# A change to a kernel

A Trainium2 kernel in raw Bass. Each change is traced through the code before it is run; then its result is given, and at the end why.

## The inputs

From the reference program:

~~~python
kernel_name = 'mk_audio_tower_d1_tok_audfeat512_r4_428c8b'
~~~

The reference program's inputs, by name, type and shape:

~~~text
x: float32 [16, 512, 128]
L0_tok_W0: float32 [128, 1024]
L0_tok_b0: float32 [128]
L0_tok_pos0: float32 [1, 127, 128]
L0_tok_W1: float32 [128, 2048]
L0_tok_b1: float32 [128]
L0_tok_pos1: float32 [1, 63, 128]
L0_tok_W2: float32 [128, 4096]
L0_tok_b2: float32 [128]
L0_tok_pos2: float32 [1, 31, 128]
L0_tok_scale_emb: float32 [3, 128]
L0_attn_w_qkv: float32 [384, 128]
L0_attn_w_agg: float32 [128, 128]
L0_attn_b_agg: float32 [128]
L0_ffn_expert_weights: float32 [1024, 2]
L0_ffn_expert_indices: int32 [1024, 2]
L0_ffn_w1: float32 [8, 128, 512]
L0_ffn_w2: float32 [8, 512, 128]
~~~

## The kernel

This version passes the check below. Parts that the changes do not touch are left out, as marked.

~~~python
from contextlib import ExitStack
import concourse.bass as bass
from concourse import mybir
F32 = mybir.dt.float32
F32R = mybir.dt.float32r
I32 = mybir.dt.int32
U32 = mybir.dt.uint32
ALU = mybir.AluOpType
ACT = mybir.ActivationFunctionType
AX_X = mybir.AxisListType.X
P = 128
BATCH, CTX = 16, 512
# ... lines 13 to 43 left out
ROUND_TILES = (3, 3, 3, 3, 3, 3, 3, 2)
ROUNDS = len(ROUND_TILES)
ROUND = max(ROUND_TILES)
TILES_BEFORE = [sum(ROUND_TILES[:n]) for n in range(ROUNDS + 1)]
# ... lines 48 to 60 left out
LATE_Z = 9
# ... lines 62 to 109 left out
def build(nc, x0, x1, wt, pos, bias, wqkv, wagg, bagg, consts, ew, ei, w1, w2, z0, out):
    with ExitStack() as ctx:
# ... lines 112 to 125 left out
        hb = sb("hb", [P, 4, 2, P])
# ... lines 127 to 165 left out
        zs = sb("zs", [P, ROUND, ROW])
# ... lines 167 to 201 left out
        w1_now = sb("w1_now", [P, ROUND, FFN])
        w2_now = sb("w2_now", [P, ROUND, FC, P])
        hidT = sb("hidT", [P, ROUND, FC, P])
        zsT = sb("zsT", [P, ROUND, P])
        y_sb = sb("y_sb", [P, 2, ROUND, P])
# ... lines 207 to 236 left out
        eps_added, rstd_ready, hb_ready = sem("eps_added"), sem("rstd_ready"), sem("hb_ready")
# ... lines 238 to 248 left out
        agg_done, h1_ready = sem("agg_done"), sem("h1_ready")
# ... lines 250 to 265 left out
        def _(sp):
# ... lines 267 to 321 left out
            for c in range(BATCH + 1):
# ... lines 323 to 329 left out
                if 0 <= n < ROUNDS - 2:
# ... lines 331 to 341 left out
        def _(pool):
# ... lines 343 to 361 left out
            def keep_h(b):
                pool.wait_ge(z_ready, b * 2 + 2)
                if b > 3:
                    pool.wait_ge(h1_ready, b - 3)
                g.tensor_tensor(hb[:, b % 4], h_sb[:], bagg_sb[:].unsqueeze(1).to_broadcast([P, 2, P]),
                                ALU.add).then_inc(hb_ready, 1)
            def ffn_rstd(b):
                pool.wait_ge(mv2_ready, 2 * b + 2)
                g.tensor_tensor(var_eps2[:], mv2[:, :, 1], eps_t[:], ALU.add).then_inc(eps2_added, 1)
                pool.wait_ge(eps2_added, b + 1)
                g.tensor_tensor(rstd2[:], var_eps2[:], mhalf_t[:], ALU.pow).then_inc(rstd2_ready, 1)
            def two_rows(b):
                pool.wait_ge(z2_ready, 2 * b + 2)
                if b == 0:
                    pool.wait_ge(routed, 1)
                    pool.wait_ge(z_cleared, 16)
                    pool.wait_ge(pairs_ready, 1)
                z = z2[:, b % 2]
                g.tensor_copy(z[:, :, 1, 0:P], z[:, :, 0, 0:P]).then_inc(z2_twice, 1)
                ids = ids_t[:].rearrange("p (t b) k -> p t b k", t=2)
                g.tensor_copy(z[:, :, :, ID], ids[:, :, b, :]).then_inc(z2_twice, 1)
                weights = ew_sb[:].rearrange("p (t b) k -> p t b k", t=2)
                g.tensor_copy(z[:, :, :, WEIGHT], weights[:, :, b, :]).then_inc(z2_twice, 1)
                pool.wait_ge(z2_twice, 3 * b + 3)
            def scatter(b, t, k):
                n, col = ffn_rows(b, t), table(b, t) * TOP_K + k
                g.indirect_dma_start(
                    z_dram, bass.IndirectOffsetOnAxis(ap=slot_u[0:n, col:col + 1], axis=0),
                    z2[0:n, b % 2, t, k, :], None).then_inc(scattered[b % 2], 16)
            def first_scores(b, blk):
                pool.wait_ge(s1_done, 2 * b + blk + 1)
            def second_scores(b, blk):
                pool.wait_ge(s2_done, 2 * b + blk + 1)
            def scatter_y(n, i):
                if not (0 <= n < ROUNDS and i < ROUND_TILES[n]):
                    return
                if n == ROUNDS - 1:
                    pool.wait_ge(y_last, i + 1)
                else:
                    pool.wait_ge(y_ready, TILES_BEFORE[n] + i + 1)
                if i == 0:
                    pool.wait_ge(idx_ready, n + 1)
                if i:
                    pool.wait_ge(y_out[n % 2], 16 * (sum(ROUND_TILES[n % 2:n:2]) + i))
                elif n:
                    pool.wait_ge(y_out[(n - 1) % 2], 16 * sum(ROUND_TILES[(n - 1) % 2:n:2]))
                else:
                    pool.wait_ge(first_stored, 32 * FFN_B)
                at = TILES_BEFORE[n] + i
                g.indirect_dma_start(rows, bass.IndirectOffsetOnAxis(ap=idx_u[:, at:at + 1], axis=0),
                                     y_sb[:, n % 2, i, :], None, compute_op=ALU.add).then_inc(y_out[n % 2], 16)
            def fetch_w1(n, lo, hi):
                if not 0 <= n < ROUNDS:
                    return
                for i in range(lo, min(hi, ROUND_TILES[n])):
                    e = pool.value_load(te_i[0:1, TILES_BEFORE[n] + i:TILES_BEFORE[n] + i + 1],
                                        min_val=0, max_val=EXPERTS - 1)
                    if n:
                        pool.wait_ge(hid_done, TILES_BEFORE[n - 1] + i + 1)
                    g.tensor_copy(w1_now[:, i, :],
                                  w1_sb[:, bass.ds(e, 1), :].rearrange("p a f -> p (a f)")).then_inc(w1_ready, 1)
            def fetch_w2(n):
                if not 0 <= n < ROUNDS:
                    return
                for i in range(ROUND_TILES[n]):
                    e = pool.value_load(te_i[0:1, TILES_BEFORE[n] + i:TILES_BEFORE[n] + i + 1],
                                        min_val=0, max_val=EXPERTS - 1)
                    if n:
                        pool.wait_ge(y_done, n)
                    g.tensor_copy(w2_now[:, i].rearrange("p c d -> p (c d)"),
                                  w2_sb[:, bass.ds(e, 1), :, :].rearrange("p a c d -> p (a c d)")).then_inc(w2_ready, 1)
            for c in range(-2, BATCH):
                n, b = c - E0, c - 2
                if n == 0:
                    pool.wait_ge(w1_in, 16)
                    pool.wait_ge(tok_done, len(UNITS))
                    fetch_w1(0, 0, ROUND)
                paced = c < BATCH - 1
                if 0 <= b - 1 < FFN_B - 1:
                    first_scores(c, 0)
# ... lines 442 to 448 stand in the diff
                        first_scores(c, 1)
                    scatter(b, 0, 0)
                    if paced:
                        second_scores(c, 0)
                    scatter(b, 0, 1)
                    if b == FFN_B - 1:
                        scatter(b, 1, 0)
                if 0 < n <= ROUNDS and paced:
# ... lines 457 to 463 stand in the diff
                if c + 2 < BATCH:
                    stage1(c + 2)
# ... lines 466 to 478 stand in the diff
                if 0 <= c - 1 < FFN_B:
                    ffn_rstd(c - 1)
        @block.scalar
        def _(act):
            s = nc.scalar
            def h_copy(b):
                act.wait_ge(h_turned, b + 1)
                if b:
                    act.wait_ge(hb_ready, b)
                    act.wait_ge(z_ready, 2 * b)
                s.copy(h_sb[:], m_ps[:, 1, 0:2 * P].rearrange("p (t d) -> p t d", t=2)).then_inc(h_ready, 1)
            def zT_copy(b):
                act.wait_ge(z_turned, b + 1)
                s.copy(zT[:], m_ps[:, 2, 0:N]).then_inc(zT_ready, 1)
            def q_high(b):
                if b in DOUBLED:
                    act.wait_ge(q_d_ready, 2 * (b - DOUBLED[0]) + 2)
                else:
                    act.wait_ge(q_done, b + 1)
                s.copy(q_hi[:, b % 2, :, 0:N], q_src(b)).then_inc(q_hi_ready, 1)
            def k_high(b):
                act.wait_ge(k_done, b + 1)
                s.activation(k_a[:, b % 2, :, 0:N], m_ps[:, 1, 0:2 * N].rearrange("p (u n) -> p u n", u=2),
                             ACT.Copy, scale=c_sb[:, C_SGN:C_SGN + 1]).then_inc(k_hi_ready, 1)
            def exps(b, blk):
                n = TILE_N[blk]
                act.wait_ge(s2_done, 2 * b + blk + 1)
                for f in range(2):
                    s.activation(probs[0:n, blk, 2 * f:2 * f + 2].rearrange("p t u n -> p t (u n)"),
                                 s_ps[0:n, 2 * f:2 * f + 2, 0:2 * NE], ACT.Exp,
                                 scale=DH ** -0.5).then_inc(probs_ready, 1)
            def half_nmaxT_copy(b):
                act.wait_ge(max_placed, b + 1)
                s.copy(nmaxT[0:64], e_ps[0:64, 0:NE]).then_inc(max_half, 1)
            def o_raw_copy(b):
                act.wait_ge(pv_done, b + 1)
                if b:
                    act.wait_ge(o_tok_ready, b)
                s.copy(o_raw[:].rearrange("p r j i -> p r (j i)")[:, :, 0:N],
                       m_ps[:, 0, 0:2 * N].rearrange("p (r n) -> p r n", r=2)).then_inc(o_raw_ready, 1)
            def late_v_copy(b):
                act.wait_ge(v_done, b + 1)
                s.copy(v_aug[:, b % 2, :, :, 0:DH],
                       m_ps[:, 0, 0:2 * P].rearrange("p (t h d) -> p t h d", t=2, h=HEADS)).then_inc(v_ready, 1)
            def weigh_y(n):
                if not 0 <= n < ROUNDS - 1:
                    return
                act.wait_ge(y_done, n + 1)
                if n >= 2:
                    act.wait_ge(y_out[n % 2], 16 * sum(ROUND_TILES[n % 2:n:2]))
                act.wait_ge(slot_w_ready, n + 1)
                for i in range(ROUND_TILES[n]):
                    at = TILES_BEFORE[n] + i
                    s.activation(y_sb[:, n % 2, i, :], e_ps[:, i * P:(i + 1) * P], ACT.Copy,
                                 scale=slot_w[:, at:at + 1]).then_inc(y_ready, 1)
            def late_zsT_copy(n):
                if not 0 < n < ROUNDS:
                    return
                m = ROUND_TILES[n]
                act.wait_ge(zs_turned, n + 1)
                s.copy(zsT[:, 0:m, :].rearrange("p i s -> p (i s)"), e_ps[:, 0:m * P]).then_inc(zsT_ready, 1)
            def last_y(i):
                n, at = ROUNDS - 1, TILES_BEFORE[ROUNDS - 1] + i
                act.wait_ge(y_last_done, i + 1)
                if i == 0:
                    act.wait_ge(y_out[n % 2], 16 * sum(ROUND_TILES[n % 2:n:2]))
                    act.wait_ge(slot_w_ready, n + 1)
                s.activation(y_sb[:, n % 2, i, :], e_ps[:, i * P:(i + 1) * P], ACT.Copy,
                             scale=slot_w[:, at:at + 1]).then_inc(y_last, 1)
            def last_exps(b):
                act.wait_ge(w1_ready, N_TILES)
                for i, (banks, f, blk) in enumerate(zip(SECOND, (0, 0, 1, 1), (0, 1, 0, 1))):
                    n = TILE_N[blk]
                    if i == 2:
                        o_raw_copy(b - 1)
                    act.wait_ge(s2_done, 2 * b + i + 1)
                    s.activation(last_probs[0:n, blk, 2 * f:2 * f + 2].rearrange("p t u n -> p t (u n)"),
                                 pair_of(banks)[0:n, :, 0:2 * NE], ACT.Exp, scale=DH ** -0.5).then_inc(probs_ready, 1)
            def gelu(n, i):
                if not (0 <= n < ROUNDS and i < ROUND_TILES[n]):
# ... lines 559 to 597 left out
            for c in range(-2, BATCH):
                n = c - E0
                experts = 0 <= n < ROUNDS
# ... lines 601 to 605 left out
                if 0 <= c + 1 < LATE_Z:
# ... lines 607 to 614 left out
                if LATE_Z <= c + 1 < BATCH:
# ... lines 616 to 638 left out
                if n == ROUNDS - 1:
# ... lines 640 to 644 left out
                if n == ROUNDS - 1:
# ... lines 646 to 651 left out
        def _(dve):
# ... lines 653 to 744 left out
            def late_h_copy(b):
                dve.wait_ge(h_turned, b + 1)
                dve.wait_ge(hb_ready, b)
# ... lines 748 to 768 left out
                dve.wait_ge(k_hi_ready, b + 1)
                unit = c_sb[:, C_SEL:C_UP].rearrange("p (u n) -> p u n", u=2)[:, :, 0:1]
                v.scalar_tensor_tensor(out=k_b[:, b % 2, :, 0:N], in0=k_a[:, b % 2, :, 0:N].bitcast(F32),
                                       scalar=c_sb[:, C_UP:C_UP + 1], in1=unit.to_broadcast([P, 2, N]),
                                       op0=ALU.mult, op1=ALU.add).then_inc(k_b_ready, 1)
            def k_low(b):
                dve.wait_ge(k_hi_ready, b + 1)
                v.scalar_tensor_tensor(out=k_a[:, b % 2, :, 0:N],
                                       in0=m_ps[:, 1, 0:2 * N].rearrange("p (u n) -> p u n", u=2),
                                       scalar=c_sb[:, C_LOW:C_LOW + 1], in1=k_a[:, b % 2, :, 0:N].bitcast(F32),
                                       op0=ALU.mult, op1=ALU.add).then_inc(k_ready, 1)
            def v_copy(b):
                dve.wait_ge(v_done, b + 1)
                if b < 2:
                    dve.wait_ge(pads_set, 2)
                v.tensor_copy(v_aug[:, b % 2, :, :, 0:DH],
                              m_ps[:, 0, 0:2 * P].rearrange("p (t h d) -> p t h d", t=2, h=HEADS)).then_inc(v_ready, 1)
            def maxima(b, blk):
                n = TILE_N[blk]
                dve.wait_ge(s1_done, 2 * b + blk + 1)
                for f in range(2):
                    src = s_ps[0:n, 2 * f:2 * f + 2, 0:2 * NE].rearrange("p t (u n) -> p t u n", u=2)[:, :, :, 0:N]
                    v.tensor_reduce(nmax[0:n, blk, 2 * f:2 * f + 2, DH:DH + 2], src, AX_X, ALU.max,
                                    negate=True).then_inc(max_ready, 1)
            def last_maxima(b):
                for i, (banks, f, blk) in enumerate(zip(FIRSTS, (0, 0, 1, 1), (0, 1, 0, 1))):
                    n = TILE_N[blk]
                    dve.wait_ge(s1_done, 2 * b + i + 1)
                    src = pair_of(banks)[0:n, :, 0:2 * NE].rearrange("p t (u n) -> p t u n", u=2)[:, :, :, 0:N]
                    v.tensor_reduce(nmax[0:n, blk, 2 * f:2 * f + 2, DH:DH + 2], src, AX_X, ALU.max,
                                    negate=True).then_inc(max_ready, 1)
            def take_max(b):
                dve.wait_ge(max_placed, b + 1)
                v.scalar_tensor_tensor(out=q_lo[:, b % 2, :, 0:N], in0=q_lo[:, b % 2, :, 0:N].bitcast(F32),
                                       scalar=c_sb[:, C_UP:C_UP + 1],
                                       in1=m_ps[:, 2, 0:N].unsqueeze(1).to_broadcast([P, 2, N]),
                                       op0=ALU.mult, op1=ALU.add).then_inc(max_in, 1)
            def nmaxT_copy(b):
                dve.wait_ge(max_placed, b + 2)
                v.tensor_copy(nmaxT[64:P], e_ps[64:P, 0:NE]).then_inc(nmaxT_ready, 1)
            def turn(b):
                dve.wait_ge(o_raw_ready, b + 1)
                v.transpose(o_tok[:].rearrange("p r j i -> p (r j i)"),
                            o_raw[:].rearrange("p r j i -> p (r j i)")).then_inc(o_tok_ready, 1)
            def norm(b):
                dve.wait_ge(o_tok_ready, b + 1)
                v.reciprocal(rden[:], o_tok[:, :, :, DH]).then_inc(rden_ready, 1)
                dve.wait_ge(rden_ready, b + 1)
                v.tensor_tensor(o_sb[:].rearrange("p j r d -> p r j d"), o_tok[:, :, :, 0:DH],
                                rden[:].unsqueeze(3).to_broadcast([P, 2, NB, DH]), ALU.mult).then_inc(o_ready, 1)
                dve.wait_ge(o_ready, b + 1)
                if b:
                    dve.wait_ge(agg_done, b)
                v.transpose(o_T[:], o_sb[:].rearrange("p j r d -> p (j r d)")).then_inc(oT_ready, 1)
            def residual(b):
                dve.wait_ge(agg_done, b + 1)
                dve.wait_ge(hb_ready, b + 1)
                if b < FFN_B:
                    dst = h1k[:, b]
                else:
                    dst = h1[:, b % 2]
                    if b - 2 >= FFN_B:
                        dve.wait_ge(stored[b % 2], 32 * ((b - FFN_B) // 2))
                src = e_ps[:, 2 * P:4 * P] if b == BATCH - 2 else m_ps[:, 2, 0:2 * P]
                v.tensor_tensor(dst, src.rearrange("p (t d) -> p t d", t=2), hb[:, b % 4], ALU.add).then_inc(h1_ready, 1)
            def last_pads(b):
                dve.wait_ge(o_raw_ready, b)
                dve.wait_ge(probs_ready, 4 * b + 1)
                v.memset(m_ps[:, 0:2, N:32 * NB], 1.0).then_inc(pads_set, 1)
            def last_norm(b):
                for r in range(2):
                    dve.wait_ge(pv_done, b + 1 + r)
                    v.transpose(o_tok[:, r].rearrange("p j i -> p (j i)"), m_ps[:, r, 0:32 * NB]).then_inc(o_tok_ready, 1)
                    dve.wait_ge(o_tok_ready, b + 1 + r)
                    v.reciprocal(rden[:, r], o_tok[:, r, :, DH]).then_inc(rden_ready, 1)
                    dve.wait_ge(rden_ready, b + 1 + r)
                    v.tensor_tensor(o_sb[:, :, r, :], o_tok[:, r, :, 0:DH],
                                    rden[:, r].unsqueeze(2).to_broadcast([P, NB, DH]), ALU.mult).then_inc(o_ready, 1)
                dve.wait_ge(o_ready, b + 2)
                dve.wait_ge(agg_done, b)
# ... lines 849 to 854 stand in the diff
                    v.tensor_tensor(h1[0:n, b % 2, t, :], s_ps[0:n, t, 0:P], hb[0:n, b % 4, t, :],
                                    ALU.add).then_inc(h1_ready, 1)
            def ffn_stats(b):
                dve.wait_ge(h1_ready, b + 1)
                for t in range(2):
                    v.bn_stats(stats2[:, t, :], h1k[:, b, t, :]).then_inc(stats2_ready, 1)
                dve.wait_ge(stats2_ready, 2 * b + 2)
                for t in range(2):
                    v.bn_aggr(mv2[:, t, :], stats2[:, t, :]).then_inc(mv2_ready, 1)
            def ffn_z(b):
                dve.wait_ge(rstd2_ready, b + 1)
                if b >= 2:
                    dve.wait_ge(scattered[b % 2], 16 * TOP_K * 2 * (b // 2))
                for t in range(2):
                    v.tensor_scalar(z2[:, b % 2, t, 0, 0:P], h1k[:, b, t, :], mv2[:, t, 0:1], rstd2[:, t:t + 1],
                                    ALU.subtract, ALU.mult).then_inc(z2_ready, 1)
            def zsT_evac(n):
                if not 0 <= n < ROUNDS:
                    return
                m = ROUND_TILES[n]
                dve.wait_ge(zs_turned, n + 1)
                v.tensor_copy(zsT[:, 0:m, :].rearrange("p i s -> p (i s)"), e_ps[:, 0:m * P]).then_inc(zsT_ready, 1)
            def slots_of(n):
                if not 0 <= n < ROUNDS:
                    return
                m = ROUND_TILES[n]
                v.tensor_copy(slot_w[:, TILES_BEFORE[n]:TILES_BEFORE[n + 1]], zs[:, 0:m, WEIGHT]).then_inc(slot_w_ready, 1)
                v.tensor_scalar(idx_u[:, TILES_BEFORE[n]:TILES_BEFORE[n + 1]], zs[:, 0:m, ID], c_sb[:, C_FREE:C_FREE + 1], None,
                                ALU.min).then_inc(idx_ready, 1)
            lo_x(0)
            lo_x(1)
            lo_w(0)
            lo_w(1)
            lo_x(2)
            lo_x(3)
            lo_w(2)
            lo_w(3)
            lo_x(4)
            lo_x(5)
            lo_w(4)
            lo_w(5)
            lo_w(6)
            lo_w(7)
            prepare_comb()
            hT_evac(0)
            prepare_consts()
            route_onehot()
            hT_evac(1)
            route_ahead()
            route_tiles()
            hT_evac(2)
            for c in range(-2, BATCH + 1):
                n = c - E0
                if (c - 1, 1) in UNIT_ENDS:
                    hT_evac(UNIT_ENDS[(c - 1, 1)])
                if c == BATCH - 1:
                    last_maxima(c)
                elif 0 <= c < BATCH:
                    maxima(c, 0)
                if c == 0:
                    v_copy(0)
                    lo_x(7)
                if 0 <= c - 2 < FFN_B:
                    ffn_z(c - 2)
                if n == 0:
                    zsT_evac(0)
                    slots_of(0)
                if c + 1 >= LATE_Z and c + 1 < BATCH:
                    ln_z(c + 1)
                if 0 <= c < BATCH - 1:
                    maxima(c, 1)
                if c == BATCH:
                    last_norm(c - 1)
                    residual(c - 2)
                    last_residual(c - 1)
                    continue
                if c == BATCH - 1:
                    nmaxT_copy(c)
                elif c >= 0:
                    take_max(c)
# ... lines 935 to 965 left out
                if c + 2 < min(LATE_Z, BATCH):
# ... lines 967 to 983 left out
        def _(pe):
# ... lines 985 to 1033 left out
            def h_turn(b):
# ... lines 1035 to 1038 left out
                if 0 <= n < ROUNDS:
# ... lines 1040 to 1213 left out
            def zs_turn(n):
                if not 0 <= n < ROUNDS:
# ... lines 1216 to 1225 left out
            def hidden(n, i):
                if not (0 <= n < ROUNDS and i < ROUND_TILES[n]):
# ... lines 1228 to 1241 left out
            def down(n, lo, hi):
                if not 0 <= n < ROUNDS:
                    return
                for i in range(lo, min(hi, ROUND_TILES[n])):
                    pe.wait_ge(w2_ready, TILES_BEFORE[n] + i + 1)
                    if i == 0:
                        pe.wait_ge(hidT_ready, TILES_BEFORE[n + 1])
                        pe.wait_ge(zsT_ready, min(n + 2, ROUNDS))
                    elif n == ROUNDS - 1:
# ... lines 1251 to 1255 left out
                    if n == ROUNDS - 1:
# ... lines 1257 to 1278 left out
            def last_cycle(b):
                s1_pair(b, 0)
                s1_pair(b, 1)
                down(ROUNDS - 1, 1, ROUND)
# ... lines 1283 to 1302 left out
            for c in range(-2, BATCH):
# ... lines 1304 to 1311 left out
                if ahead1 and c + 1 < LATE_Z:
# ... lines 1313 to 1320 left out
                if ahead1 and c + 1 >= LATE_Z:
# ... lines 1322 to 1348 left out
                down(n, 0, 1 if n == ROUNDS - 1 else 2)
# ... lines 1350 to 1355 left out
                if n < ROUNDS - 1:
                    down(n, 2, ROUND)
# ... lines 1358 to 1424 left out
~~~

## The check

Each version is built for the chip and then run in the instruction-level simulator with its race detector on. The run must end, and the outputs must be finite and agree with the reference within bounds. A version can fail by a data race, a semaphore race, a deadlock, NaN or inf, wrong values, a read of memory that it has not written, or a refusal by the build. The simulator fills memory that was never written with NaN and refuses most reads of bytes that still belong to an earlier tile. The race detector takes semaphore waits and drains, with what follows from them, as order. Queue order serves between TensorE's matmuls and transposes, except in the row-tile case below; on another engine it does not order a compute instruction's write after an earlier compute instruction's read, whatever the distance. It also counts as data races, when nothing orders them, two engines on one PSUM bank and 32-partition quadrant, reads included; two matmuls from different row tiles of one tiling mode into one bank and quadrant; and two Pool instructions in which different Q7 cores both read or both write the same 16 partitions, the cores being counted from each operand's start partition. A wait on an engine's compute instruction covers its earlier compute instructions. Most reads of SBUF or PSUM bytes last written under another tensor's name are refused, padding included.

## Change 1, to the kernel above

~~~diff
--- before.py
+++ after.py
@@ -442,7 +442,14 @@
                     scatter(b - 1, 1, 1)
                 if n == 0:
                     pool.wait_ge(w2_in, 16)
+                if n > 0:
+                    fetch_w1(n, 2, ROUND)
                 fetch_w2(n)
+                if LATE_Z <= c + 1 < BATCH:
+                    keep_h(c + 1)
+                if n >= 0:
+                    fetch_w1(n + 1, 0, 1)
+                scatter_y(n - 2, 2)
                 if 0 <= b < FFN_B:
                     two_rows(b)
                     if paced:
@@ -457,7 +464,7 @@
                     first_scores(c, 1)
                 scatter_y(n - 1, 0)
                 if n >= 0:
-                    fetch_w1(n + 1, 0, 2)
+                    fetch_w1(n + 1, 1, 2)
                 if 0 < n <= ROUNDS and paced:
                     second_scores(c, 0)
                 scatter_y(n - 1, 1)
@@ -466,13 +473,8 @@
                 if b == FFN_B - 1:
                     second_scores(c, 1)
                     scatter(b, 1, 1)
-                if c + 2 < BATCH:
+                if c + 2 < LATE_Z:
                     keep_h(c + 2)
-                if n >= 0:
-                    fetch_w1(n + 1, 2, ROUND)
-                if 0 < n <= ROUNDS and paced:
-                    second_scores(c, 1)
-                scatter_y(n - 1, 2)
                 if 0 <= b < FFN_B - 1:
                     second_scores(c, 1)
                     scatter(b, 1, 0)
@@ -849,6 +851,7 @@
                 v.transpose(o_T[:], o_sb[:].rearrange("p j r d -> p (j r d)")).then_inc(oT_ready, 1)
             def last_residual(b):
                 dve.wait_ge(stored[b % 2], 32 * ((b - FFN_B) // 2))
+                dve.wait_ge(hb_ready, b + 1)
                 for t in range(2):
                     n = TILE_N[t]
                     dve.wait_ge(agg_done, b + 1 + t)
~~~

### Trace

1. The diff, in order.
 - Pool loop, head of cycle c: adds `fetch_w1(n, 2, ROUND)` for n > 0 (w1_now slot 2, `w1_ready`), `keep_h(c + 1)` for c+1 in 9..15 (h_sb, hb, `hb_ready`), `fetch_w1(n + 1, 0, 1)` (w1_now slot 0), and `scatter_y(n - 2, 2)` (y_sb, rows, `y_out`).
 - Pool, middle: `fetch_w1(n + 1, 0, 2)` becomes `(1, 2)`.
 - Pool, tail: `keep_h(c + 2)` is limited to c+2 < 9; the tail fetch, `second_scores(c, 1)` for 0 < n <= ROUNDS, and `scatter_y(n - 1, 2)` go.
 - Vector `last_residual`: adds `dve.wait_ge(hb_ready, b + 1)`.

2. The offset E0 is not printed. `down(n, 0, 1 if n == ROUNDS - 1 else 2)` stands in the PE loop, and `last_cycle` does `down(ROUNDS - 1, 1, ROUND)`. Thus round 7 starts one cycle before the last, c = 14, and E0 = 7. The last Pool cycle, c = 15, has n = 8, which also fits `0 < n <= ROUNDS`.

3. Is every `keep_h` issued once and in order? Tail: c = -2..6 gives b = 0..8. Cycle 7 gives none, since 9 < LATE_Z is false and c+1 = 8 is below LATE_Z. Head: c = 8..14 gives b = 9..15. That is sixteen increments in order, so `hb_ready` still means b+1 rows kept.

4. Does keep_h(9) touch hb or h_sb too late or too early? It waits `z_ready` >= 20 and `h1_ready` >= 6. Slot 9 % 4 = 1 was last used by batch 5, whose residual is the sixth increment. keep_h(15) waits `h1_ready` >= 12, residual 11, slot 3. The overwrite of h_sb stands behind `dve.wait_ge(hb_ready, b)` in `late_h_copy`, so batch 10 cannot land before keep_h(9) has read. The buffer order holds by counts, wherever the call stands.

5. Can the later `keep_h` close a cycle? At c = 8 Pool waits `ln_z(9)`, which the Vector loop issues in its cycle 8 after `maxima(8, 0)`. Its statistics come through `stage1(9)`, in Pool cycle 7. `late_h_copy(10)` needs `hb_ready` >= 10, hence keep_h(9), which now stands before stage1(10) in the Pool queue. If stage1(10) waits for statistics of batch 10, the chain runs forward: ln_z(9), keep_h(9), late_h_copy(10), stage1(10). Cycle 7: late_h_copy(9) needs keep_h(8), given in cycle 6. Last: keep_h(15) at c = 14 needs ln_z(15), same Vector cycle, fed by stage1(15) at c = 13. The exact place of late_h_copy and the body of stage1 are left out; printed counts form no cycle.

6. w1 tiles. At n = 0 the code fetches round 0 tiles 0..2, then (1,0) and (1,1). At n = 1 it fetches (1,2), (2,0), (2,1). At n = 6: (6,2), (7,0), (7,1). At n = 7, `range(2, min(3, 2))` is empty and round 8 returns. The increments keep the order 0,1,2 of each round, total 23 = N_TILES, reached in cycle 13, so `last_exps` waiting `w1_ready` >= N_TILES is fed.

7. Is slot 2 overwritten while PE reads? fetch (n,2) waits `hid_done` >= TILES_BEFORE[n-1] + 3; for n = 1 that is 3, the end of hidden(0,2). fetch (2,0) at n = 1 waits 3 + 1 = 4, hidden(1,0), which needs `w1_ready` for that tile, issued in cycle n = 0. hidden(1,2) needs a fetch at the head of the same cycle, before anything that waits on this cycle's PE work. The old place of that fetch was behind keep_h(c + 2), which waited for the next Vector cycle's ln_z, so the new place asks for less. This closes both the race and the hang.

8. `fetch_w2(n)` waits `y_done` >= n, from down(n-1). It now has only fetch (n,2) before it, satisfied by hidden(n-1,2), and down(n-1) follows that on PE. down(n) gets its w2 before keep_h(c + 1) is reached. No loop.

9. Scatters. Sequence for round m: tiles 0 and 1 at n = m+1, tile 2 at n = m+2, before (m+1,0). For m = 6 tile 2 falls at n = 8, c = 15, inside the loop; round 7 has two tiles, both at n = 8. Nothing is lost. Waits: (0,2) at n = 2 wants `y_out[0]` >= 16*(0+2) = 32; (1,0) wants `y_out[0]` >= 48; (6,2) wants 16*(9+2) = 176; (7,0) wants `y_out[0]` >= 192. Every accumulating DMA thus follows the full count of its forerunner, as the Trainium skill page "DMA: Bandwidth & Descriptors" demands of accumulates on shared bytes.

10. May y_sb be refilled before tile 2 goes out? `weigh_y(n)` waits `y_out[n % 2]` for all tiles of n-2: weigh_y(2) wants 48, which includes (0,2). That DMA is now at the head of Pool cycle n = 2, behind keep_h(10) and fetch (3,0). If ACT reaches weigh_y(2) it waits `y_done` >= 3, after hidden(2,0), so fetch (3,0) can pass; keep_h(10) needs ln_z(10), early in the same Vector cycle. `last_y(0)` wants `y_out[1]` >= 144, which includes (5,2), at Pool n = 7 behind keep_h(15). The same argument serves, and it is the tightest point for a hang. idx_u columns are per tile, and tile 0 already waited `idx_ready`.

11. What went with `second_scores(c, 1)`? A wait `s2_done` >= 2c+2 on Pool. For n > 0 the surviving Pool accesses include hb, w1_now, w2_now, y_sb and the stage1 buffers. The printed ones have their own waits, among them `h1_ready`, `hid_done`, `y_done`, `y_ready` and, for round 7, `y_last`. None touches the scores. stage1's own waits are not printed.

12. `last_residual(15)` reads hb slot 3 and now waits `hb_ready` >= 16, met by keep_h(15) at Pool c = 14, which depends on nothing of Vector cycle 16. The read is ordered directly, no longer through another chain. Operands are the same Pool copies and adds in SBUF, with starts unchanged, so no Q7 partition split alters and no space grows.

13. Weighing. Counts, order of increments and end cases agree for all four moved calls. The riskiest new access is the delayed `scatter_y(n - 2, 2)` reading y_sb, closed by `act.wait_ge(y_out[n % 2], 16 * sum(ROUND_TILES[n % 2:n:2]))`; next is the delayed keep_h, closed by `dve.wait_ge(hb_ready, b)`. What remains is a possible hang through unprinted placements. The forecast is a pass.

Verdict before the run: it passes the check (chance of passing: 82 in 100).

### Result

The version passed the check.

## Why change 1 passed

A near version failed with a data race:

~~~text
RaceCondition: Single-core race (core 0)
READ(hb) without proper synchronization with prior op WRITE(hb) which is Pool instruction #173, but this READ is only synchronized with Pool instructions through #172.
Prior Instruction I-1294 :  PL TensorTensor wait:S[h1_ready]>=12 out=[dt.float32@hb_set+768:[[1024, 128], [1, 256]]] in=[dt.float32@h_sb_set:[[256, 128], [1, 256]], dt.float32@bagg_sb_set:[[128, 128], [0, 2], [1, 128]]] op=AluOpType.add  update:S[hb_ready]++1
[cut]
~~~

From that version to this one:

~~~diff
--- before.py
+++ after.py
@@ -852,4 +852,5 @@
             def last_residual(b):
                 dve.wait_ge(stored[b % 2], 32 * ((b - FFN_B) // 2))
+                dve.wait_ge(hb_ready, b + 1)
                 for t in range(2):
                     n = TILE_N[t]
~~~

`last_residual(15)` is the weak place. It reads `hb[0:n, b % 4, t, :]`, slot 3, which keep_h(15) writes on Pool. The near version lacks only `dve.wait_ge(hb_ready, b + 1)` in `last_residual`.

The message names that write: `wait:S[h1_ready]>=12` is b - 3 for b = 15, and `hb_set+768` is 3 × 256, slot 3. The reader is cut off but is likely `last_residual(15)`. The read was ordered only through Pool #172, and the write is #173.

Before the change, keep_h(15) stood in the tail of Pool cycle 13, ahead of `fetch_w2(7)` in cycle 14. PE waits `w2_ready` in `down`, and Vector waits on PE through `agg_done`. A wait on an engine's compute instruction covers its earlier compute instructions, so this chain likely carried the write. Now keep_h(15) follows `fetch_w2(7)` directly, so #172 is likely that fetch's last copy, and the chain stops one instruction short.

`residual(14)` waits only for `hb_ready` >= 15. The new wait requires 16, the increment of keep_h(15) itself. The deciding rule comes from the check's text: semaphore waits and what follows from them count as order. The message shows the missing link.

On a chip. No chip run of this version is shown, and a pass in the simulator leaves that open.

The trace in hindsight. The forecast was right. Step 12 decided it: slot 3, count 16, and an order that is direct. It did not trace the lost chain: the write formerly preceded `fetch_w2(7)` and now follows it.

Step 13 is false where it says the delayed keep_h is "closed by `dve.wait_ge(hb_ready, b)`". That line, in `late_h_copy`, guards the overwrite of h_sb. The read of hb slot 3 by `last_residual(15)` is closed by the added `dve.wait_ge(hb_ready, b + 1)`, value 16.

The counts in steps 3, 4, 6 and 9 hold on recount: 16 keeps, 23 tiles, and waits 32, 48, 176 and 192. Steps 5, 7, 10 and 11 rested partly on left-out placements or the body of `stage1`. The pass settles the hang doubt of steps 5 and 10 for the simulator.

To carry over. When a producer is moved later on its queue, list each reader that was ordered only by a wait on a later instruction of that queue, and check that the reader waits, directly or through a chain, for the producer's own increment or for that of a compute instruction that still follows it on that queue, the last batch's special routine included.
